# A change to a kernel

A Trainium2 kernel in raw Bass. Each change is traced through the code before it is run; then its result is given, and at the end why.

## The inputs

From the reference program:

~~~python
kernel_name = 'mk_adj_ffn_d1_adj_r2_12a894'
_drawn_inputs = setup_inputs
def setup_inputs(seed: int=0):
    np.random.seed(seed)
    _w = jnp.asarray
    def _rec_inputs():
        import jax
        import jax.numpy as jnp
        _gk = jax.random.key(seed)
        x = -0.0005207 + 1.001 * jax.random.normal(jax.random.fold_in(_gk, 1), (4096, 128), jnp.float32)
        _a = jax.random.bernoulli(jax.random.fold_in(_gk, 2), 0.00195312, (4096, 4096))
        _af = _a.astype(jnp.float32)
        adj = _af
        return (x, adj)
    x, adj = _rec_inputs()
    def _L0_gnn_setup():
        import jax, jax.numpy as jnp
        import numpy as np
        N, M, D = (4096, 4096, 128)
        GAMMA = 0.1
        NEG = -9000000000000000.0
        XAVIER_GAIN = 1.414
        key = jax.random.key(seed)
        k1, k2, k3, k4, k5 = jax.random.split(key, 5)
        input1 = jax.random.normal(k1, (N, D), dtype=jnp.float32)
        input2 = jax.random.normal(k2, (M, D), dtype=jnp.float32)
        adj = (jax.random.uniform(k3, (N, M)) < 0.004).astype(jnp.float32)
        std = XAVIER_GAIN * float(np.sqrt(2.0 / (D + 1)))
        a1 = jax.random.normal(k4, (D, 1), dtype=jnp.float32) * std
        a2 = jax.random.normal(k5, (D, 1), dtype=jnp.float32) * std
        return {'input1': input1, 'input2': input2, 'adj': adj, 'a1': a1, 'a2': a2}
    _L0_gnn_all = _L0_gnn_setup()
    _L0_gnn_in = {k: v for k, v in _L0_gnn_all.items() if k in ('input2', 'a1', 'a2')}
    del _L0_gnn_all
    def _L0_ffn_setup():
        import jax, jax.numpy as jnp
        import numpy as np
        IN_CH = 128
        OUT_CH = 128
        key = jax.random.key(seed)
        kx, kw, kb = jax.random.split(key, 3)
        x = jax.random.normal(kx, (8, 2048, IN_CH), dtype=jnp.float32)
        bound = 1.0 / np.sqrt(IN_CH)
        weight = jax.random.uniform(kw, (OUT_CH, IN_CH), dtype=jnp.float32, minval=-bound, maxval=bound)
        bias = jax.random.uniform(kb, (OUT_CH,), dtype=jnp.float32, minval=-bound, maxval=bound)
        return {'x': x, 'weight': weight, 'bias': bias}
    _L0_ffn_all = _L0_ffn_setup()
    _L0_ffn_in = {k: v for k, v in _L0_ffn_all.items() if k in ('weight', 'bias')}
    del _L0_ffn_all
    return {'x': x, 'adj': adj, 'L0_gnn_input2': _L0_gnn_in['input2'], 'L0_gnn_a1': _L0_gnn_in['a1'], 'L0_gnn_a2': _L0_gnn_in['a2'], 'L0_ffn_weight': _L0_ffn_in['weight'], 'L0_ffn_bias': _L0_ffn_in['bias']}
def setup_inputs(seed=0):
    import zlib
    import numpy as np
    out = dict(_drawn_inputs(seed))
    spreads = {}
    factors = {'L0_ffn_bias': 3.466}
    for name, (base, spread) in spreads.items():
        noise = np.random.default_rng([zlib.crc32(name.encode()), seed]).standard_normal(out[name].shape)
        drawn = base * np.exp(spread * noise) if base else spread * noise
        out[name] = jnp.asarray(drawn.astype(out[name].dtype))
    for name, factor in factors.items():
        out[name] = (out[name] * factor).astype(out[name].dtype)
    return out
~~~

## The kernel

This version passes the check below. Parts that the changes do not touch are left out, as marked.

~~~python
from contextlib import ExitStack
from math import log
import concourse.bass as bass
from concourse import mybir
ALU = mybir.AluOpType
ACT = mybir.ActivationFunctionType
AX = mybir.AxisListType
F32 = mybir.dt.float32
F16 = mybir.dt.float16
I32 = mybir.dt.int32
BF16 = mybir.dt.bfloat16
P = 128
N, M, D = 4096, 4096, 128
TILES = 2
CHUNK = TILES * P
CHUNKS = N // CHUNK
JT = M // P
QUARTERS = 4
QJ = JT // QUARTERS
BUFS = 4
WC = D + 1
EPS = 1e-5
SLOPE = 0.2
GAMMA = 0.1
WSCALE = 4096.0
LOSCALE = 2048.0
STEEP = -1e30
TINY = 1e-30
EPI = 7
PRE = 7
S2_RANGE = 17.0
RANGE_AT = CHUNKS - 2
IN2_LIMIT = 65000.0
IN2_FLOOR = 16.0
NEG = 9e15
GEN = 31
PAIRED = [*range(3, CHUNKS - 4), CHUNKS - 3]
SPREAD = 5
AHEAD = 3
def gnn_ffn(nc, x, adj, in2, a_pair, w_t, bias, s1_rows, out):
    with ExitStack() as ctx:
        def sb(name, shape, dt):
            return ctx.enter_context(nc.sbuf_tensor(name, shape, dt))
        def ps(name, shape, dt):
            return ctx.enter_context(nc.psum_tensor(name, shape, dt))
        def sem(name):
            return ctx.enter_context(nc.semaphore(name))
        adj_all = sb("adj_all", [P, BUFS, JT, CHUNK], BF16)
        adj_b = [adj_all[:, b, :, :] for b in range(BUFS)]
        stage = adj_all[:, 2:4, :, :].rearrange("p f a b -> p (f a b)").bitcast(F32).rearrange(
            "p (q r) -> p q r", q=QUARTERS)
        plus = [sb(f"plus{b}", [P, JT, CHUNK], BF16) for b in range(2)]
        minus = [sb(f"minus{b}", [P, JT, CHUNK], BF16) for b in range(2)]
        steep = sb("steep", [P, 2, QJ, CHUNK], BF16)
        weights = [sb(f"weights_{k}", [P, JT * 2 * WC], F16) for k in "yuv"]
        w_y, w_u, w_v = [w[:, :].rearrange("p (t a b) -> p t a b", a=2, b=WC) for w in weights]
        in2_f = plus[1][:, :, :].rearrange("p a b -> p (a b)").bitcast(F32).rearrange(
            "p (t d) -> p t d", d=D)
# ... lines 59 to 63 left out
        xn = late[:, 0, :].rearrange("p (t d) -> p t d", d=D)
        xn_t = late[:, 1, :]
        x1_bias = late[:, 2, :].rearrange("p (t d) -> p t d", d=D)
        o_buf = [late[:, 3 + b, :] for b in range(2)]
# ... lines 68 to 71 left out
        wt_sb = sb("wt_sb", [P, D], F32)
# ... lines 73 to 99 left out
        lin2 = [[sb(f"lin2_{b}_{t}", [P, D], F32) for t in range(TILES)] for b in range(AHEAD)]
        zc = [sb(f"zc{t}", [P, 3], F32) for t in range(TILES)]
        deg = [[sb(f"deg{b}_{t}", [P, 1], F32) for t in range(TILES)] for b in range(AHEAD)]
        x1 = [sb(f"x1_{b}", [P, TILES, D], F32) for b in range(2)]
        post_st = sb("post_st", [P, TILES, 6], F32)
        post_mv = sb("post_mv", [P, TILES, 2], F32)
        post_var = sb("post_var", [P, TILES], F32)
        post_rstd = sb("post_rstd", [P, TILES], F32)
        in2_top = sb("in2_top", [P, QUARTERS], F32)
        range_col = sb("range_col", [P, 8], F32)
        outside = sb("outside", [1, 1], I32)
        acc_y = [ps(f"acc_y{t}", [P, 512], F32) for t in range(TILES)]
        acc_u = [ps(f"acc_u{t}", [P, 512], F32) for t in range(TILES)]
        acc_v = [ps(f"acc_v{t}", [P, 512], F32) for t in range(TILES)]
        turned = ps("turned", [P, 512], F32)
        small = ps("small", [P, 512], F32)
        xnt_ps = turned[:, 0:CHUNK]
        ffn_ps = small[:, 0:CHUNK]
        spread_ps = small[:, CHUNK:2 * CHUNK]
        a_row = late[0:1, 0, :]
        a_ps = turned[:, 0:2 * D]
        outside_ps = small[0:1, CHUNK:CHUNK + 1]
        def as_f32(buf):
            return buf[:, :, :].rearrange("p a b -> p (a b)").bitcast(F32).rearrange(
                "p (q r) -> p q r", q=2)
        halves = [as_f32(plus[0]), as_f32(plus[1])]
        gen_e = [halves[q // 2][:, q % 2, :] for q in range(QUARTERS)]
        halves_m = [as_f32(minus[0]), as_f32(minus[1])]
        gen_mask = [halves_m[q // 2][:, q % 2, :] for q in range(QUARTERS)]
        gen_in2 = weights[0][:, :].bitcast(F32).rearrange(
            "p (t d) -> p t d", d=WC)
        gen_max = weights[2][:, :].bitcast(F32)[:, 0:QUARTERS * CHUNK]
        gen_mcol = post_var
        g_ps = acc_v[1][:, 0:P]
        g_bc_ps = acc_v[1][:, P:P + 1]
        in2_landed = [sem(f"in2_landed{q}") for q in range(QUARTERS)]
        a_landed = sem("a_landed")
        a_spread = sem("a_spread")
        a_ready = sem("a_ready")
        ffn_w_landed = sem("ffn_w_landed")
        adj_landed = [[sem(f"adj_landed{b}_{q}") for q in range(QUARTERS)] for b in range(BUFS)]
        xpre_landed = [sem(f"xpre_landed{b}") for b in range(2)]
        xres_landed = [sem(f"xres_landed{b}") for b in range(2)]
# ... lines 143 to 184 left out
        plus_ready = sem("plus_ready")
        minus_ready = sem("minus_ready")
        u_done = sem("u_done")
        tile_done = sem("tile_done")
# ... lines 189 to 192 left out
        y_left = sem("y_left")
        tile_left = sem("tile_left")
        post_stats = sem("post_stats")
        post_moments = sem("post_moments")
        post_pool = sem("post_pool")
        xn_ready = sem("xn_ready")
        xn_turned = sem("xn_turned")
        xnt_ready = sem("xnt_ready")
        ffn_done = sem("ffn_done")
        x1b_ready = sem("x1b_ready")
        out_ready = sem("out_ready")
        def cols(tile):
            return slice(tile * P, (tile + 1) * P)
        def run_slots(slot):
            for c in range(CHUNKS):
                slot(c, c % BUFS)
        def landed(n, b):
            return 16 * (n // 2 + 1)
        def s1_in(n, b):
            return 16 * ((n - b) // 2 - (SPREAD - b + 1) // 2 + 1)
        def adj_in(n, f):
            return 16 * (n // BUFS + 1)
        def inner(c):
            return c >= 1
        def y_chunk(c):
            if c == CHUNKS - 3:
                return CHUNKS - 1
            return c + AHEAD if c + AHEAD < CHUNKS - 1 else None
        def ahead(c, k):
            return c + k < CHUNKS
        def wait_apart(eng, signal, value):
            eng.wait_ge(signal, value)
            eng.sem_inc(waits_apart)
        def range_left(eng):
            eng.wait_ge(outside_ready, 1)
            return eng.value_load(outside[0:1, 0:1], min_val=0, max_val=P)
        block = ctx.enter_context(nc.Block())
        @block.sync
        def _(sp):
            def load_res(n, b):
                sp.wait_ge(y_left, 2 * n - 2)
                sp.dma_start(x_res[b][:, :, :], x[n]).then_inc(xres_landed[b], 16)
            def store_s1(n, b):
                if n < SPREAD:
                    sp.wait_ge(s1_ready, n + 1)
                    sp.dma_start(s1_rows[n:n + 1, :], s1_bc[b][0:1, :]).then_inc(s1_stored[b], 16)
                else:
                    sp.wait_ge(pre_pool, PRE * n + 3)
                    sp.dma_start(s1_rows[n].rearrange("(t p) -> p t", p=P), pre_s1[b][:, :],
                                 allow_slow_non_contiguous=True).then_inc(s1_stored[b], 16)
                    sp.wait_ge(s1_stored[b], landed(n, b))
                    sp.wait_ge(steep_done, 4 * n - 4)
                    sp.dma_start(s1_bc[b][:, :], s1_rows[n].partition_broadcast(P)).then_inc(s1_landed[b], 16)
# ... lines 246 to 296 left out
        def _(pool):
# ... lines 298 to 303 left out
            def load_adj(n, quarters=range(QUARTERS)):
                for q in quarters:
                    nc.gpsimd.dma_start(
                        adj_b[n % BUFS][:, q * QJ:(q + 1) * QJ, :].rearrange("p a b -> p (a b)"),
                        adj[n, q]).then_inc(adj_landed[n % BUFS][q], 16)
# ... lines 309 to 352 left out
            def factor_columns():
# ... lines 354 to 362 left out
                nc.gpsimd.tensor_tensor(b_rest[:, :], b_lifted[:, :], w_u[:, :, 0, D],
                                        ALU.subtract).then_inc(lifted, 1)
                nc.gpsimd.tensor_tensor(w_v[:, :, 1, D], d_lifted[:, :], w_v[:, :, 0, D],
                                        ALU.subtract).then_inc(factor_cols, 1)
                pool.wait_ge(lifted, 5)
                nc.gpsimd.tensor_scalar(w_u[:, :, 1, D], b_rest[:, :], LOSCALE, 1.0, ALU.mult, ALU.mult)\
# ... lines 369 to 380 left out
            for c in range(CHUNKS):
# ... lines 382 to 386 left out
                if c + BUFS < CHUNKS:
                    pool.wait_ge(y_done, 2 * c + 2)
                    pool.wait_ge(minus_ready, 4 * c + 4)
                    load_adj(c + BUFS)
                if c + 2 < CHUNKS:
                    factors(c + 2, b, False)
            def last_rstd(n, t):
                wait_apart(pool, post_moments, TILES * n + t + 1)
                nc.gpsimd.tensor_scalar(post_var[:, t:t + 1], post_mv[:, t, 1:2], EPS, None,
                                        ALU.add).then_inc(post_pool, 1)
                pool.wait_ge(post_pool, 2 * n + 2 * t + 1)
                nc.gpsimd.tensor_tensor(post_rstd[:, t:t + 1], post_var[:, t:t + 1], neg_half[:, t:t + 1],
                                        ALU.pow).then_inc(post_pool, 1)
            def last_bias(n, t, b):
                wait_apart(pool, epi_step, EPI * (2 * n + t) + EPI)
                nc.gpsimd.tensor_tensor(x1_bias[:, t, :], x1[b][:, t, :], bias_bc[:, :], ALU.add)\
                    .then_inc(x1b_ready, 1)
            last = CHUNKS - 1
            last_rstd(last, 0)
            pool.wait_ge(out_ready, last)
            last_bias(last, 0, last % 2)
            last_bias(last, 1, last % 2)
            last_rstd(last, 1)
            with pool.If(range_left(pool) != 0):
                with pool.Fori(0, CHUNKS) as n:
                    wait_apart(pool, gen_step, GEN * n + 23)
                    nc.gpsimd.tensor_scalar(post_var[:, :], post_mv[:, :, 1], EPS, None,
                                            ALU.add).then_inc(gen_step, 1)
                    pool.wait_ge(gen_step, GEN * n + 24)
                    nc.gpsimd.tensor_tensor(post_rstd[:, :], post_var[:, :], neg_half[:, :],
                                            ALU.pow).then_inc(gen_step, 1)
        @block.scalar
        def _(act):
            def sign_tests(n, q, b):
                h = q % 2
                if q >= 2 or n >= 1:
                    act.wait_ge(plus_ready, 4 * n + q - 1)
                for k in range(QJ):
                    jt = q * QJ + k
                    ins = nc.scalar.activation(steep[:, h, k, :], s1_bc[b][:, :], ACT.Relu,
                                               bias=steep_s2[:, jt:jt + 1], scale=STEEP)
                ins.then_inc(steep_done, 1)
            def exps(n, b):
                act.wait_ge(pre_pool, PRE * (n + 1))
                if n >= 2:
                    act.wait_ge(tile_left, 2 * n - 2)
                nc.scalar.activation(ac[b][:, :, :], ac_arg[b][:, :, :], ACT.Exp).then_inc(ac_ready, 1)
            def numerator(n, t, b):
                act.wait_ge(u_done, 2 * n + t + 1)
                act.wait_ge(ac_ready, n + 1)
                nc.scalar.activation(num[t][:, :], acc_u[t][:, 0:WC], ACT.Copy,
                                     scale=ac[b][:, 0, t:t + 1]).then_inc(num_ready, 1)
            def copy_spread(n, b):
                act.wait_ge(s1_spread, n + 1)
                if n >= 2:
                    act.wait_ge(steep_done, 4 * n - 4)
                    act.wait_ge(plus_ready, 4 * n - 4)
                    act.wait_ge(s1_stored[b], landed(n, b) - 16)
                nc.scalar.activation(s1_bc[b][:, :], spread_ps, ACT.Copy).then_inc(s1_ready, 1)
            def copy_turned(n):
                act.wait_ge(xn_turned, n + 1)
                if inner(n):
                    act.wait_ge(ffn_done, n)
                nc.scalar.activation(xn_t, xnt_ps, ACT.Copy).then_inc(xnt_ready, 1)
            act.wait_ge(a_spread, 1)
            nc.scalar.activation(a1_bc[:, :], a_ps[:, 0:D], ACT.Copy).then_inc(a_ready, 1)
# ... lines 453 to 457 left out
            def high_u(q):
                act.wait_ge(u_val, q + 1)
                nc.scalar.activation(w_u[:, q * QJ:(q + 1) * QJ, 0, 0:D], val_u[q % 2], ACT.Copy,
                                     scale=1.0 / LOSCALE).then_inc(u_high, 1)
            def high_v(q):
                act.wait_ge(v_val, q + 1)
                nc.scalar.activation(w_v[:, q * QJ:(q + 1) * QJ, 0, 0:D], val_v[q % 2], ACT.Copy,
                                     scale=WSCALE).then_inc(v_high, 1)
            def value_v(q):
                if q >= 2:
                    act.wait_ge(v_low, q - 1)
                for k in range(QJ):
                    jt = q * QJ + k
                    ins = nc.scalar.activation(val_v[q % 2][:, k, :], in2_f[:, jt, :], ACT.Copy,
                                               scale=bd[:, 1, jt:jt + 1])
                ins.then_inc(v_val, 1)
# ... lines 474 to 481 left out
            act.wait_ge(bd_ready, 1)
            for q in range(QUARTERS):
                value_v(q)
                if q == 2:
                    sign_tests(0, 2, 0)
                high_u(q)
                high_v(q)
            sign_tests(0, 3, 0)
            copy_spread(1, 1)
            exps(0, 0)
            def slot(c, f):
                b = f % 2
                def prepare(q):
                    if ahead(c, 1):
                        if q == 0 and c + 1 < SPREAD:
                            act.wait_ge(s1_ready, c + 2)
                        elif q == 0:
                            act.wait_ge(s1_landed[1 - b], s1_in(c + 1, 1 - b))
                        sign_tests(c + 1, q, 1 - b)
                order = [0, 1, "first", "second", 2, 3, "copies"] if c == 0 else \
                    [0, 1, "first", "second", "copies", 2, 3] if c == 1 else \
                    [0, 1, "first", "second", 2, "copies", 3] if c in PAIRED else \
                    [0, 1, "first", 2, 3, "second", "copies"] if ahead(c, 1) else \
                    ["first", "copies", "second"]
                for step in order:
                    if step == "copies":
                        if c + 2 < SPREAD:
                            copy_spread(c + 2, b)
                        if inner(c):
                            copy_turned(c - 1)
                    elif step == "first":
                        numerator(c, 0, b)
                    elif step == "second":
                        numerator(c, 1, b)
                    else:
                        prepare(step)
                    if step == 3 and ahead(c, 1):
                        exps(c + 1, 1 - b)
            run_slots(slot)
            for t in range(TILES):
                act.wait_ge(xn_turned, CHUNKS + t)
                if t == 0:
                    act.wait_ge(ffn_done, CHUNKS - 1)
                nc.scalar.activation(xn_t[:, cols(t)], xnt_ps[:, cols(t)], ACT.Copy).then_inc(xnt_ready, 1)
            with act.If(range_left(act) != 0):
                with act.Fori(0, CHUNKS) as n:
# ... lines 528 to 532 left out
        def _(pe):
            def turn(n):
                pe.wait_ge(xn_ready, n + 1)
                if inner(n):
                    pe.wait_ge(xnt_ready, n)
                for t in range(TILES):
                    ins = nc.tensor.transpose(xnt_ps[:, cols(t)], xn[:, t, :], ident[:, :])
                ins.then_inc(xn_turned, 1)
            def spread(n, b):
                pe.wait_ge(pre_pool, PRE * n + 3)
                if n >= 1:
                    pe.wait_ge(s1_ready, n)
                if n >= 4:
                    pe.wait_ge(out_ready, n - 3)
                for t in range(TILES):
                    ins = nc.tensor.matmul(spread_ps[:, cols(t)], pre_s1[b][:, t:t + 1].to_broadcast([P, P]),
                                           ident[:, :], start=True, stop=True)
                ins.then_inc(s1_spread, 1)
            def linear(n):
                pe.wait_ge(xnt_ready, n + 1)
                pe.wait_ge(s1_ready, min(n + 4, SPREAD))
                if inner(n):
                    pe.wait_ge(out_ready, n)
                if n == RANGE_AT:
                    pe.wait_ge(range_step, 5)
                    nc.tensor.matmul(outside_ps, range_col[:, 6:7], ones[:, 0:1],
                                     start=True, stop=True).then_inc(outside_summed, 1)
                for t in range(TILES):
                    ins = nc.tensor.matmul(ffn_ps[:, cols(t)], xn_t[:, cols(t)], wt_sb[:, :],
                                           start=True, stop=True)
                ins.then_inc(ffn_done, 1)
            def quarter(acc, left, right, t, q, width=2 * WC):
                for jt in range(q * QJ, (q + 1) * QJ):
                    ins = nc.tensor.matmul(acc[:, 0:width], left[:, jt, cols(t)],
                                           right[:, jt, :, :].rearrange("p a b -> p (a b)")[:, 0:width],
                                           start=(jt == 0), stop=(jt == JT - 1))
                return ins
            def pair(acc, left, right, q, width=2 * WC):
                ends = [None] * TILES
                for jt in range(q * QJ, (q + 1) * QJ):
                    for t in range(TILES):
                        ends[t] = nc.tensor.matmul(acc[t][:, 0:width], left[:, jt, cols(t)],
                                                   right[:, jt, :, :].rearrange("p a b -> p (a b)")[:, 0:width],
                                                   start=(jt == 0), stop=(jt == JT - 1))
                return ends
            def product(acc, left, right, t, ready, c):
                for q in range(QUARTERS):
                    if t == 0:
                        pe.wait_ge(ready, 4 * c + q + 1)
                    ins = quarter(acc, left, right, t, q)
                return ins
            def masked_pair(acc, left, right, ready, signal, c):
                for q in range(QUARTERS):
                    pe.wait_ge(ready, 4 * c + q + 1)
                    ends = pair(acc, left, right, q)
                for ins in ends:
                    ins.then_inc(signal, 1)
            def y_pair(n, f):
                pe.wait_ge(y_left, 2 * n)
                for q in range(QUARTERS):
                    pe.wait_ge(adj_landed[f][q], adj_in(n, f))
                    ends = pair(acc_y, adj_b[f], w_y, q, WC + D)
                for ins in ends:
                    ins.then_inc(y_done, 1)
            def y_quarter(n, q):
                if n and q == 0:
                    pe.wait_ge(y_left, 2 * n)
                pe.wait_ge(adj_landed[n][q], 16)
                ends = pair(acc_y, adj_b[n], w_y, q, WC + D)
                if q == QUARTERS - 1:
                    for ins in ends:
                        ins.then_inc(y_done, 1)
            def masked_quarter(n, q):
                pe.wait_ge(plus_ready, 4 * n + q + 1)
                if not n:
                    pe.wait_ge(u_low, q + 1)
                if n and q == 0:
                    for t in range(TILES):
                        pe.wait_ge(tile_left, t + 1)
                        quarter(acc_u[t], plus[n], w_u, t, q)
                else:
                    ends = pair(acc_u, plus[n], w_u, q)
                if q == QUARTERS - 1:
                    for ins in ends:
                        ins.then_inc(u_done, 1)
                pe.wait_ge(minus_ready, 4 * n + q + 1)
                if not n:
                    pe.wait_ge(v_low, q + 1)
                ends = pair(acc_v, minus[n], w_v, q)
                if q == QUARTERS - 1:
                    for ins in ends:
                        ins.then_inc(tile_done, 1)
            def warm(count):
                for _ in range(count):
                    nc.tensor.matmul(acc_v[0][:, 0:P], ident[:, :], ones[:, :], start=True, stop=True)
            pe.wait_ge(consts_ready, 1)
            pe.wait_ge(a_landed, 16)
            nc.tensor.matmul(a_ps, ones[0:1, :], a_row, start=True, stop=True).then_inc(a_spread, 1)
            warm(12)
            spread(0, 0)
# ... lines 633 to 635 left out
            pe.wait_ge(smax_ready, 1)
            nc.tensor.transpose(g_ps[0:1, :], s2_max[:, :], ident[:, :]).then_inc(smax_turned, 1)
            pe.wait_ge(top_ready, 1)
            nc.tensor.matmul(g_bc_ps, ones[0:1, :], top[0:1, :], start=True, stop=True).then_inc(top_spread, 1)
            for q in range(1, QUARTERS):
                pe.wait_ge(wy_ready, q + 1)
# ... lines 642 to 645 left out
            pe.wait_ge(g_ready, 1)
            pe.wait_ge(factor_cols, 2)
            masked_quarter(0, 0)
            y_quarter(1, 3)
            masked_quarter(0, 1)
            spread(1, 1)
            y_quarter(2, 0)
            y_quarter(2, 1)
            masked_quarter(0, 2)
            y_quarter(2, 2)
            y_quarter(2, 3)
            masked_quarter(0, 3)
            for q in range(QUARTERS):
                y_quarter(3, q)
            spread(2, 0)
            def slot(c, f):
                b = f % 2
                if not inner(c):
                    return
                if not ahead(c, 1):
                    pe.wait_ge(tile_left, 2 * c - 1)
                    product(acc_u[0], plus[b], w_u, 0, plus_ready, c).then_inc(u_done, 1)
                    product(acc_v[0], minus[b], w_v, 0, minus_ready, c).then_inc(tile_done, 1)
                    turn(c - 1)
                    pe.wait_ge(tile_left, 2 * c)
                    product(acc_u[1], plus[b], w_u, 1, plus_ready, c).then_inc(u_done, 1)
                    linear(c - 1)
                    for q in range(QUARTERS - 1):
                        quarter(acc_v[1], minus[b], w_v, 1, q)
                    turn_tile(0)
                    quarter(acc_v[1], minus[b], w_v, 1, QUARTERS - 1).then_inc(tile_done, 1)
                    return
                if c == 1:
                    for q in range(QUARTERS):
                        masked_quarter(1, q)
                    spread(3, 1)
                    pe.wait_ge(ffn_w_landed, 32)
                    turn(0)
                elif c in PAIRED:
                    pe.wait_ge(tile_left, 2 * c)
                    masked_pair(acc_u, plus[b], w_u, plus_ready, u_done, c)
                    if c + 2 < SPREAD:
                        spread(c + 2, b)
                    turn(c - 1)
                    masked_pair(acc_v, minus[b], w_v, minus_ready, tile_done, c)
                    y_pair(y_chunk(c), y_chunk(c) % BUFS)
                    linear(c - 1)
                    return
                else:
                    for t in range(TILES):
                        pe.wait_ge(tile_left, 2 * c + t - 1)
                        product(acc_u[t], plus[b], w_u, t, plus_ready, c).then_inc(u_done, 1)
                        if t == 1:
                            if c + 2 < SPREAD:
                                spread(c + 2, b)
                            turn(c - 1)
                        product(acc_v[t], minus[b], w_v, t, minus_ready, c).then_inc(tile_done, 1)
                if y_chunk(c) is not None:
                    y_pair(y_chunk(c), y_chunk(c) % BUFS)
                linear(c - 1)
            def turn_tile(t):
                pe.wait_ge(xn_ready, CHUNKS + t)
                if t == 0:
                    pe.wait_ge(xnt_ready, CHUNKS - 1)
                nc.tensor.transpose(xnt_ps[:, cols(t)], xn[:, t, :], ident[:, :]).then_inc(xn_turned, 1)
            def linear_tile(t):
                pe.wait_ge(xnt_ready, CHUNKS + t)
                if t == 0:
                    pe.wait_ge(out_ready, CHUNKS - 1)
                nc.tensor.matmul(ffn_ps[:, cols(t)], xn_t[:, cols(t)], wt_sb[:, :],
                                 start=True, stop=True).then_inc(ffn_done, 1)
            run_slots(slot)
            linear_tile(0)
            turn_tile(1)
            linear_tile(1)
            with pe.If(range_left(pe) != 0):
                pe.wait_ge(gen_ones, 1)
                with pe.Fori(0, CHUNKS) as n:
                    pe.wait_ge(gen_step, GEN * n + 8)
                    for t in range(TILES):
                        ins = nc.tensor.transpose(turned[:, cols(t)], gen_max[:, cols(t)], ident[:, :])
                    ins.then_inc(gen_step, 1)
                    pe.wait_ge(gen_step, GEN * n + 11)
                    nc.tensor.matmul(small[:, 0:CHUNK], ones[:, :], late[:, 0, :],
                                     start=True, stop=True).then_inc(gen_step, 1)
                    pe.wait_ge(gen_step, GEN * n + 15)
                    for acc, left in ((acc_u, gen_e), (acc_y, [stage[:, q, :] for q in range(QUARTERS)])):
                        for t in range(TILES):
                            for jt in range(JT):
                                k = (jt % QJ) * CHUNK + t * P
                                ins = nc.tensor.matmul(acc[t][:, 0:WC], left[jt // QJ][:, k:k + P],
# ... lines 737 to 748 left out
        def _(dve):
# ... lines 750 to 766 left out
            def masks(n, q, b, f):
                qs = slice(q * QJ, (q + 1) * QJ)
                dve.wait_ge(adj_landed[f][q], adj_in(n, f))
                dve.wait_ge(steep_done, 4 * n + q + 1)
                nc.vector.tensor_tensor(plus[b][:, qs, :], adj_b[f][:, qs, :], steep[:, q % 2, :, :],
                                        ALU.is_gt).then_inc(plus_ready, 1)
                dve.wait_ge(plus_ready, 4 * n + q + 1)
                nc.vector.tensor_tensor(minus[b][:, qs, :], adj_b[f][:, qs, :], plus[b][:, qs, :],
                                        ALU.subtract).then_inc(minus_ready, 1)
            def linear_part(n, t, b):
                g = 2 * n + t
# ... lines 778 to 781 left out
                if n >= AHEAD:
                    dve.wait_ge(tile_left, g + 1 - 2 * AHEAD)
                nc.vector.scalar_tensor_tensor(out=x_res[b][:, t, :], in0=acc_y[t][:, 0:D], scalar=y_scale,
                                               in1=x_res[b][:, t, :], op0=ALU.mult,
                                               op1=ALU.add).then_inc(lin_step, 1)
                nc.vector.tensor_scalar(deg[n % AHEAD][t][:, :], acc_y[t][:, D:WC], GAMMA, None,
                                        ALU.mult).then_inc(lin_step, 1)
                dve.wait_ge(lin_step, 2 * g + 2)
                nc.vector.scalar_tensor_tensor(out=lin2[n % AHEAD][t][:, :], in0=acc_y[t][:, WC:WC + D], scalar=y_scale,
                                               in1=x_res[b][:, t, :], op0=ALU.mult,
                                               op1=ALU.add).then_inc(y_left, 1)
            def epilogue(n, t, b):
                g = 2 * n + t
                def after(step):
                    dve.wait_ge(epi_step, EPI * g + step)
                dve.wait_ge(num_ready, g + 1)
                nc.vector.scalar_tensor_tensor(out=num2[t][:, :], in0=acc_u[t][:, WC:2 * WC],
                                               scalar=ac[b][:, 1, t:t + 1], in1=num[t][:, :],
                                               op0=ALU.mult, op1=ALU.add).then_inc(epi_step, 1)
                after(1)
                dve.wait_ge(tile_done, g + 1)
                nc.vector.scalar_tensor_tensor(out=num[t][:, :], in0=acc_v[t][:, 0:WC],
                                               scalar=ac[b][:, 2, t:t + 1], in1=num2[t][:, :],
                                               op0=ALU.mult, op1=ALU.add).then_inc(epi_step, 1)
                after(2)
                nc.vector.scalar_tensor_tensor(out=num2[t][:, :], in0=acc_v[t][:, WC:2 * WC],
                                               scalar=ac[b][:, 2, t:t + 1], in1=num[t][:, :],
                                               op0=ALU.mult, op1=ALU.add).then_inc(epi_step, 1)
                after(3)
                nc.vector.tensor_scalar(zc[t][:, 0:1], num2[t][:, D:WC], TINY, None, ALU.max).then_inc(epi_step, 1)
                after(4)
                nc.vector.reciprocal(zc[t][:, 1:2], zc[t][:, 0:1]).then_inc(epi_step, 1)
                after(5)
                nc.vector.tensor_tensor(zc[t][:, 2:3], zc[t][:, 1:2], deg[n % AHEAD][t][:, :], ALU.mult).then_inc(epi_step, 1)
                after(6)
                dve.wait_ge(y_left, g + 1)
                nc.vector.scalar_tensor_tensor(out=x1[b][:, t, :], in0=num2[t][:, 0:D], scalar=zc[t][:, 2:3],
                                               in1=lin2[n % AHEAD][t][:, :], op0=ALU.mult, op1=ALU.add)\
                    .then_inc(epi_step, 1)
                after(7)
                nc.vector.bn_stats(post_st[:, t, :], x1[b][:, t, :]).then_inc(tile_left, 1)
            def post_start(n):
                if inner(n):
                    wait_apart(dve, post_pool, 2 * n)
                wait_apart(dve, tile_left, 2 * n + 2)
                for t in range(TILES):
                    nc.vector.bn_aggr(post_mv[:, t, :], post_st[:, t, :]).then_inc(post_moments, 1)
            def post_end(n, b):
                dve.wait_ge(post_pool, 2 * n + 2)
                dve.wait_ge(post_moments, 2 * n + 2)
                if inner(n):
                    dve.wait_ge(xn_turned, n)
                for t in range(TILES):
                    ins = nc.vector.tensor_scalar(xn[:, t, :], x1[b][:, t, :], post_mv[:, t, 0:1],
                                                  post_rstd[:, t:t + 1], ALU.subtract, ALU.mult)
                ins.then_inc(xn_ready, 1)
            def finish(n, b):
                dve.wait_ge(ffn_done, n + 1)
                dve.wait_ge(x1b_ready, n + 1)
                if n >= 2:
                    dve.wait_ge(out_stored[b], 16 * (n // 2))
                if n == RANGE_AT:
                    dve.wait_ge(outside_summed, 1)
                    nc.vector.tensor_copy(outside[:, :], outside_ps).then_inc(outside_ready, 1)
                nc.vector.tensor_tensor(o_buf[b], ffn_ps, late[:, 2, :],
                                        ALU.add).then_inc(out_ready, 1)
            def range_check(q):
                nc.vector.tensor_reduce(in2_top[:, q:q + 1], w_y[:, q * QJ:(q + 1) * QJ, 0, 0:D], AX.XY, ALU.max,
# ... lines 850 to 871 left out
            def low_y(q):
                qs = slice(q * QJ, (q + 1) * QJ)
                dve.wait_ge(wy_high, q + 1)
                nc.vector.scalar_tensor_tensor(out=w_y[:, qs, 1, 0:D], in0=in2_f[:, qs, :], scalar=WSCALE,
                                               in1=w_y[:, qs, 0, 0:D], op0=ALU.mult,
                                               op1=ALU.subtract).then_inc(wy_ready, 1)
            pre_start(0, 0)
            dve.wait_ge(a_ready, 2)
# ... lines 880 to 891 left out
            def value_u(q):
                qs = slice(q * QJ, (q + 1) * QJ)
                if q >= 2:
                    dve.wait_ge(u_low, q - 1)
                nc.vector.scalar_tensor_tensor(
                    out=val_u[q % 2], in0=in2_f[:, qs, :], scalar=WSCALE * LOSCALE,
                    in1=bd[:, 0, qs].unsqueeze(2).to_broadcast([P, QJ, D]),
                    op0=ALU.mult, op1=ALU.mult).then_inc(u_val, 1)
            def low_u(q):
                qs = slice(q * QJ, (q + 1) * QJ)
                dve.wait_ge(u_high, q + 1)
                dve.wait_ge(u_val, q + 1)
                nc.vector.scalar_tensor_tensor(out=w_u[:, qs, 1, 0:D], in0=w_u[:, qs, 0, 0:D], scalar=-LOSCALE,
                                               in1=val_u[q % 2], op0=ALU.mult, op1=ALU.add).then_inc(u_low, 1)
            def low_v(q):
                qs = slice(q * QJ, (q + 1) * QJ)
                dve.wait_ge(v_high, q + 1)
                dve.wait_ge(v_val, q + 1)
                nc.vector.scalar_tensor_tensor(out=w_v[:, qs, 1, 0:D], in0=val_v[q % 2], scalar=WSCALE,
                                               in1=w_v[:, qs, 0, 0:D], op0=ALU.mult,
                                               op1=ALU.subtract).then_inc(v_low, 1)
            dve.wait_ge(s2_ready, QUARTERS)
            nc.vector.tensor_reduce(s2_max[:, :], s2[:, :], AX.X, ALU.max).then_inc(smax_ready, 1)
            nc.vector.tensor_scalar(steep_s2[:, QJ:JT], s2[:, QJ:JT], STEEP, None, ALU.mult).then_inc(s2_signs, 1)
            low_y(1)
            dve.wait_ge(smax_turned, 1)
# ... lines 918 to 921 left out
            nc.vector.tensor_scalar(bd_arg[:, 0, :], s2[:, :], g_col[:, 0:1], None,
                                    ALU.subtract).then_inc(bd_arg_ready, 1)
            nc.vector.tensor_scalar(bd_arg[:, 1, :], s2[:, :], g_col[:, 0:1], SLOPE,
                                    ALU.subtract, ALU.mult).then_inc(bd_arg_ready, 1)
            low_y(2)
            low_y(3)
# ... lines 928 to 944 left out
            def slot(c, f):
                b = f % 2
                if inner(c) and y_chunk(c - 1) is not None:
                    for t in range(TILES):
                        linear_part(y_chunk(c - 1), t, y_chunk(c - 1) % 2)
                if inner(c):
                    if c >= 2:
                        finish(c - 2, b)
                    post_end(c - 1, 1 - b)
                if not inner(c):
                    dve.wait_ge(u_low, QUARTERS)
                    dve.wait_ge(v_low, QUARTERS)
                    masks(1, 0, 1, 1)
                    for t in range(TILES):
                        linear_part(2, t, 0)
                if ahead(c, 2):
                    pre_start(c + 2, b)
                if c >= RANGE_AT - QUARTERS and c < RANGE_AT:
                    range_check(c - RANGE_AT + QUARTERS)
                if not ahead(c, 1):
                    epilogue(c, 0, b)
                    last_moments(c, 0)
                    last_normal(c, 0, b)
                    finish(c - 1, 1 - b)
                    epilogue(c, 1, b)
                    last_moments(c, 1)
                    last_finish(c, 0, b)
                    last_normal(c, 1, b)
                    last_finish(c, 1, b)
                    return
                order = ["first", "second", 1, 2, 3] if c == 0 else \
                    [0, 1, 2, "first", "second", 3] if c in PAIRED else \
                    [0, 1, "first", 2, 3, "second"]
                for step in order:
                    if step == "first":
                        epilogue(c, 0, b)
                    elif step == "second":
                        epilogue(c, 1, b)
                    elif ahead(c, 1):
                        masks(c + 1, step, 1 - b, (f + 1) % BUFS)
                post_start(c)
            def last_moments(n, t):
                if t == 0:
                    wait_apart(dve, post_pool, 2 * n)
                wait_apart(dve, tile_left, 2 * n + t + 1)
                nc.vector.bn_aggr(post_mv[:, t, :], post_st[:, t, :]).then_inc(post_moments, 1)
            def last_normal(n, t, b):
                dve.wait_ge(post_pool, 2 * n + 2 * t + 2)
                dve.wait_ge(post_moments, 2 * n + t + 1)
                if t == 0:
                    dve.wait_ge(xn_turned, n)
                nc.vector.tensor_scalar(xn[:, t, :], x1[b][:, t, :], post_mv[:, t, 0:1],
                                        post_rstd[:, t:t + 1], ALU.subtract, ALU.mult).then_inc(xn_ready, 1)
            def last_finish(n, t, b):
                dve.wait_ge(ffn_done, n + t + 1)
                dve.wait_ge(x1b_ready, n + t + 1)
                if t == 0:
                    dve.wait_ge(out_stored[b], 16 * (n // 2))
                nc.vector.tensor_tensor(o_buf[b][:, cols(t)], ffn_ps[:, cols(t)], x1_bias[:, t, :],
                                        ALU.add).then_inc(out_ready, 1)
            run_slots(slot)
            with dve.If(range_left(dve) != 0):
                dve.wait_ge(gen_weights, 16)
                nc.vector.memset(gen_in2[:, :, D:WC], 1.0).then_inc(gen_ones, 1)
                with dve.Fori(0, CHUNKS) as n:
                    quarters = range(QUARTERS)
                    def after(step):
                        dve.wait_ge(gen_step, GEN * n + step)
                    dve.wait_ge(gen_loaded, 16 * 6 * n + 16 * 6)
                    for jt in range(JT):
                        k = (jt % QJ) * CHUNK
                        ins = nc.vector.tensor_scalar(gen_e[jt // QJ][:, k:k + CHUNK], s1_bc[0][:, :],
                                                      s2[:, jt:jt + 1], None, ALU.add)
                    ins.then_inc(gen_step, 1)
                    after(1)
                    for q in quarters:
                        ins = nc.vector.scalar_tensor_tensor(out=gen_e[q], in0=gen_e[q], scalar=SLOPE, in1=gen_e[q],
                                                             op0=ALU.mult, op1=ALU.max)
                    ins.then_inc(gen_step, 1)
                    after(2)
                    for q in quarters:
# ... lines 1026 to 1054 left out
                    after(12)
                    nc.vector.tensor_copy(s1_bc[1][:, :], small[:, 0:CHUNK]).then_inc(gen_step, 1)
                    after(13)
                    for q in quarters:
# ... lines 1059 to 1097 left out
                    after(27)
                    nc.vector.tensor_copy(xn_t, xnt_ps).then_inc(gen_step, 1)
                    after(29)
                    for t in range(TILES):
# ... lines 1102 to 1104 left out
                    nc.vector.tensor_tensor(o_buf[0], ffn_ps, late[:, 2, :],
                                            ALU.add).then_inc(gen_step, 1)
def kernel(x, adj, L0_gnn_input2, L0_gnn_a1, L0_gnn_a2, L0_ffn_weight, L0_ffn_bias):
    import numpy as np
# ... lines 1109 to 1122 left out
    aps = [nc.dram_tensor(name, a.shape, F32, kind="ExternalInput").ap() for name, a in arrays.items()]
    s1_rows = nc.dram_tensor("s1_rows", (CHUNKS, CHUNK), F32, kind="Internal").ap()
    out = nc.dram_tensor("out", (CHUNKS, P, TILES * D), F32, kind="ExternalOutput").ap()
# ... lines 1126 to 1129 left out
~~~

## The check

Each version is built for the chip and then run in the instruction-level simulator with its race detector on. The run must end, and the outputs must be finite and agree with the reference within bounds. A version can fail by a data race, a semaphore race, a deadlock, NaN or inf, wrong values, a read of memory that it has not written, or a refusal by the build. The simulator fills memory that was never written with NaN and refuses most reads of bytes that still belong to an earlier tile. The race detector takes semaphore waits and drains, with what follows from them, as order. Queue order serves between TensorE's matmuls and transposes, except in the row-tile case below; on another engine it does not order a compute instruction's write after an earlier compute instruction's read, whatever the distance. It also counts as data races, when nothing orders them, two engines on one PSUM bank and 32-partition quadrant, reads included; two matmuls from different row tiles of one tiling mode into one bank and quadrant; and two Pool instructions in which different Q7 cores both read or both write the same 16 partitions, the cores being counted from each operand's start partition. A wait on an engine's compute instruction covers its earlier compute instructions. Most reads of SBUF or PSUM bytes last written under another tensor's name are refused, padding included.

## Change 1, to the kernel above

~~~diff
--- before.py
+++ after.py
@@ -34,7 +34,6 @@
 IN2_FLOOR = 16.0
 NEG = 9e15
 GEN = 31
-PAIRED = [*range(3, CHUNKS - 4), CHUNKS - 3]
 SPREAD = 5
 AHEAD = 3
 def gnn_ffn(nc, x, adj, in2, a_pair, w_t, bias, s1_rows, out):
@@ -118,6 +117,7 @@
         spread_ps = small[:, CHUNK:2 * CHUNK]
         a_row = late[0:1, 0, :]
         a_ps = turned[:, 0:2 * D]
+        last_ps = [small[:, 0:P], acc_y[1][:, 0:P]]
         outside_ps = small[0:1, CHUNK:CHUNK + 1]
         def as_f32(buf):
             return buf[:, :, :].rearrange("p a b -> p (a b)").bitcast(F32).rearrange(
@@ -500,7 +500,6 @@
                         sign_tests(c + 1, q, 1 - b)
                 order = [0, 1, "first", "second", 2, 3, "copies"] if c == 0 else \
                     [0, 1, "first", "second", "copies", 2, 3] if c == 1 else \
-                    [0, 1, "first", "second", 2, "copies", 3] if c in PAIRED else \
                     [0, 1, "first", 2, 3, "second", "copies"] if ahead(c, 1) else \
                     ["first", "copies", "second"]
                 for step in order:
@@ -581,12 +580,19 @@
                         pe.wait_ge(ready, 4 * c + q + 1)
                     ins = quarter(acc, left, right, t, q)
                 return ins
-            def masked_pair(acc, left, right, ready, signal, c):
+            def both(t, b, c):
                 for q in range(QUARTERS):
-                    pe.wait_ge(ready, 4 * c + q + 1)
-                    ends = pair(acc, left, right, q)
-                for ins in ends:
-                    ins.then_inc(signal, 1)
+                    pe.wait_ge(plus_ready, 4 * c + q + 1)
+                    pe.wait_ge(minus_ready, 4 * c + q + 1)
+                    for jt in range(q * QJ, (q + 1) * QJ):
+                        last_u = nc.tensor.matmul(acc_u[t][:, 0:2 * WC], plus[b][:, jt, cols(t)],
+                                                  w_u[:, jt, :, :].rearrange("p a b -> p (a b)"),
+                                                  start=(jt == 0), stop=(jt == JT - 1))
+                        last_v = nc.tensor.matmul(acc_v[t][:, 0:2 * WC], minus[b][:, jt, cols(t)],
+                                                  w_v[:, jt, :, :].rearrange("p a b -> p (a b)"),
+                                                  start=(jt == 0), stop=(jt == JT - 1))
+                last_u.then_inc(u_done, 1)
+                last_v.then_inc(tile_done, 1)
             def y_pair(n, f):
                 pe.wait_ge(y_left, 2 * n)
                 for q in range(QUARTERS):
@@ -664,8 +670,7 @@
                     return
                 if not ahead(c, 1):
                     pe.wait_ge(tile_left, 2 * c - 1)
-                    product(acc_u[0], plus[b], w_u, 0, plus_ready, c).then_inc(u_done, 1)
-                    product(acc_v[0], minus[b], w_v, 0, minus_ready, c).then_inc(tile_done, 1)
+                    both(0, b, c)
                     turn(c - 1)
                     pe.wait_ge(tile_left, 2 * c)
                     product(acc_u[1], plus[b], w_u, 1, plus_ready, c).then_inc(u_done, 1)
@@ -681,25 +686,13 @@
                     spread(3, 1)
                     pe.wait_ge(ffn_w_landed, 32)
                     turn(0)
-                elif c in PAIRED:
-                    pe.wait_ge(tile_left, 2 * c)
-                    masked_pair(acc_u, plus[b], w_u, plus_ready, u_done, c)
+                else:
+                    for t in range(TILES):
+                        pe.wait_ge(tile_left, 2 * c + t - 1)
+                        both(t, b, c)
                     if c + 2 < SPREAD:
                         spread(c + 2, b)
                     turn(c - 1)
-                    masked_pair(acc_v, minus[b], w_v, minus_ready, tile_done, c)
-                    y_pair(y_chunk(c), y_chunk(c) % BUFS)
-                    linear(c - 1)
-                    return
-                else:
-                    for t in range(TILES):
-                        pe.wait_ge(tile_left, 2 * c + t - 1)
-                        product(acc_u[t], plus[b], w_u, t, plus_ready, c).then_inc(u_done, 1)
-                        if t == 1:
-                            if c + 2 < SPREAD:
-                                spread(c + 2, b)
-                            turn(c - 1)
-                        product(acc_v[t], minus[b], w_v, t, minus_ready, c).then_inc(tile_done, 1)
                 if y_chunk(c) is not None:
                     y_pair(y_chunk(c), y_chunk(c) % BUFS)
                 linear(c - 1)
@@ -712,7 +705,9 @@
                 pe.wait_ge(xnt_ready, CHUNKS + t)
                 if t == 0:
                     pe.wait_ge(out_ready, CHUNKS - 1)
-                nc.tensor.matmul(ffn_ps[:, cols(t)], xn_t[:, cols(t)], wt_sb[:, :],
+                else:
+                    pe.wait_ge(y_left, 2 * CHUNKS)
+                nc.tensor.matmul(last_ps[t], xn_t[:, cols(t)], wt_sb[:, :],
                                  start=True, stop=True).then_inc(ffn_done, 1)
             run_slots(slot)
             linear_tile(0)
@@ -964,16 +959,15 @@
                 if not ahead(c, 1):
                     epilogue(c, 0, b)
                     last_moments(c, 0)
-                    last_normal(c, 0, b)
+                    last_centre(c, 0, b)
                     finish(c - 1, 1 - b)
                     epilogue(c, 1, b)
                     last_moments(c, 1)
+                    last_centre(c, 1, b)
                     last_finish(c, 0, b)
-                    last_normal(c, 1, b)
                     last_finish(c, 1, b)
                     return
                 order = ["first", "second", 1, 2, 3] if c == 0 else \
-                    [0, 1, 2, "first", "second", 3] if c in PAIRED else \
                     [0, 1, "first", 2, 3, "second"]
                 for step in order:
                     if step == "first":
@@ -988,20 +982,21 @@
                     wait_apart(dve, post_pool, 2 * n)
                 wait_apart(dve, tile_left, 2 * n + t + 1)
                 nc.vector.bn_aggr(post_mv[:, t, :], post_st[:, t, :]).then_inc(post_moments, 1)
-            def last_normal(n, t, b):
-                dve.wait_ge(post_pool, 2 * n + 2 * t + 2)
+            def last_centre(n, t, b):
                 dve.wait_ge(post_moments, 2 * n + t + 1)
                 if t == 0:
                     dve.wait_ge(xn_turned, n)
-                nc.vector.tensor_scalar(xn[:, t, :], x1[b][:, t, :], post_mv[:, t, 0:1],
-                                        post_rstd[:, t:t + 1], ALU.subtract, ALU.mult).then_inc(xn_ready, 1)
+                nc.vector.tensor_scalar(xn[:, t, :], x1[b][:, t, :], post_mv[:, t, 0:1], None,
+                                        ALU.subtract).then_inc(xn_ready, 1)
             def last_finish(n, t, b):
                 dve.wait_ge(ffn_done, n + t + 1)
                 dve.wait_ge(x1b_ready, n + t + 1)
                 if t == 0:
                     dve.wait_ge(out_stored[b], 16 * (n // 2))
-                nc.vector.tensor_tensor(o_buf[b][:, cols(t)], ffn_ps[:, cols(t)], x1_bias[:, t, :],
-                                        ALU.add).then_inc(out_ready, 1)
+                dve.wait_ge(post_pool, 2 * n + 2 * t + 2)
+                nc.vector.scalar_tensor_tensor(out=o_buf[b][:, cols(t)], in0=last_ps[t],
+                                               scalar=post_rstd[:, t:t + 1], in1=x1_bias[:, t, :],
+                                               op0=ALU.mult, op1=ALU.add).then_inc(out_ready, 1)
             run_slots(slot)
             with dve.If(range_left(dve) != 0):
                 dve.wait_ge(gen_weights, 16)
~~~

### Trace

1. The diff, in order.
   - `PAIRED` is deleted, with its ACT and DVE slot orders.
   - `last_ps = [small[:, 0:P], acc_y[1][:, 0:P]]` is new.
   - `masked_pair` becomes `both(t, b, c)`, which interleaves acc_u[t] and acc_v[t] matmuls and increments `u_done` and `tile_done`.
   - The last PE slot uses `both(0, b, c)`. Chunks 2..14 use `both` twice, then spread and turn.
   - `linear_tile` writes `last_ps[t]`; t=1 also waits `y_left >= 32`.
   - `last_normal` becomes `last_centre`, which only subtracts and has no post_pool wait. The last slot is reordered.
   - `last_finish` waits post_pool and multiplies by `post_rstd`.

2. `both` and accumulation. Do two interleaved groups clear each other's written-bits? acc_u[t] and acc_v[t] are separate [P, 512] F32 tensors of 2 KiB per partition, each one bank. The Trainium skill's PSUM page limits a start matmul's clearing to its own bank and the quadrants written. At jt=0 each group starts in its own bank; at jt=31 each stops. Width 258 fits 512. The groups are separate.

3. Signals of `both`. `last_u.then_inc(u_done, 1)` sits on the jt=31 acc_u matmul, after which only last_v, in another bank, follows for this t. Counts at c=2 are u_done 5 and 6, tile_done 5 and 6. ACT waits `2 * n + t + 1` = 5 and 6, and the epilogue waits g+1 = 5 and 6. The counts agree.

4. Reuse of the accumulators. At c=2, t=0, PE waits tile_left 3, which is epilogue(1,0); t=1 waits 4. Each bn_stats increment follows DVE's reads of acc_u[t] and acc_v[t], and num_ready covers the ACT read. At c=8 the waits are 15 and 16; at c=14 they are 27 and 28. At c=15, `both(0, ...)` follows tile_left 29 and the t=1 products follow 30. While t=1 is being written, the epilogue of t=0 reads only the t=0 banks.

5. Operand readiness. `both` waits plus_ready and minus_ready up to 4c+4, so t=1 and the last slot's unwaited quarters are covered. Do masks(c+1) overwrite plus[1-b] while PE reads it? Its last masked readers were chunk c-1, and epilogue(c-1,1) waited tile_done 2c. DVE passes that before slot c, for both buffers.

6. Does the uniform order deadlock? Take c=8.
   - DVE: linear_part(10) needs y_pair(10) from PE slot 7. finish(6) needs linear(6), and post_end(7) needs turn(6), both from PE slot 7. Then come masks(9,0), masks(9,1), and epilogue(8,0).
   - ACT: sign tests 0 and 1 wait plus_ready 35 and 36, already reached. numerator(8,0) needs PE's first `both`, whose masks(8) came in DVE slot 7. Tests 2 and 3 wait 37 and 38, from masks(9,0) and masks(9,1).
   - PE: the second `both` needs tile_left 16, from slot 7. turn(7) needs xn_ready 8. y_pair(11) needs y_left 22, given by linear_part(10). linear(7) needs xnt_ready 8 from ACT "copies" and out_ready 7 from finish(6).
   
   Each wait points to earlier work, so no cycle closes.

7. Edge c=2. spread(4) now follows both tiles. It waits s1_ready 4, from ACT slot 1, and out_ready 1, from finish(0). copy_spread(4) runs in ACT's final "copies" and raises s1_ready to 5 before copy_turned(1); linear(1) wants min(5,5). spread writes `small` after finish(0) has read it. At c=13, `y_chunk` gives 15 and the y_left wait is 30, met after chunk 14's parts in DVE slot 12. At c=14 it gives None.

8. exps moves ahead of the second numerator for formerly paired chunks. exps(c+1) writes ac[1-b] after tile_left 2c, when epilogue(c-1) has finished with it. numerator(c,1) reads ac[b]. The two touch different tensors.

9. Centring. `post_end` had formed (x1-mean)*rstd; the last chunk now forms x1-mean, multiplies by the weight, then by a per-row rstd. Output partitions are rows, because xn_t supplies the stationary columns. `post_rstd[:, t:t+1]` therefore scales the correct row, and the bias is outside the product. The value is algebraically unchanged.

10. Waits lost with last_normal. last_centre(15,0) reads post_mv after post_moments 31 and writes xn after xn_turned 15. last_centre(15,1) waits 32; its xn tile was released by the same turn(14). x1 is covered by tile_left 31 or 32. Does bn_aggr for t=1 collide with Pool's late read of post_mv? last_rstd(15,0) reads only `post_mv[:, 0, 1:2]`, and chunk 14's Pool use was closed by post_pool 30. Pool writes post_rstd[:,0] only after post_moments 31, past post_end(14)'s read.

11. New rstd waits. Pool raises post_pool from 30 to 32 for t=0 and to 34 for t=1. last_finish waits 32 and 34. Pool's order is last_rstd 0, out_ready 15, bias 0, bias 1, last_rstd 1. DVE supplies finish(14), epilogue(15,1) and post_moments 32 before last_finish(15,0), so Pool never depends on last_finish.

12. The tail of PE. turn_tile(0) waits xn_ready 16; ACT copies after ffn_done 15 and gives xnt_ready 16. linear_tile(0) also waits out_ready 15, so finish(14) has left `small`. turn_tile(1) waits xn_ready 17, now raised before last_finish(0). It writes `turned`, whose first ACT read was closed by xnt_ready 16. linear_tile(1) can overlap DVE's read of `small`; does it share that bank? It writes acc_y[1], so it does not.

13. Who else holds acc_y[1]? The last y chunk is 15, issued at c=13. Its linear_part at DVE slot 14 brings y_left to 32 = 2*CHUNKS on its last acc_y[1] read. PE waits exactly that. The start matmul writes all 128 columns that DVE reads after ffn_done 17. The fallback rewrites acc_y only after gen_step signals that DVE makes after last_finish.

14. Operand legality. last_finish takes one PSUM tensor, an SBUF [P,1] scalar and an SBUF tensor, and writes fp32 SBUF. last_centre has one scalar and one operation. The output count stays 17 after both finishes, so unseen store waits keep their numbers. Parts of post and pre_start are not printed; nothing is inferred from them.

15. Weighing. The riskiest new access is linear_tile(1) into acc_y[1] beside DVE's read of `small`. `pe.wait_ge(y_left, 2 * CHUNKS)` and the separate bank close it. The early centring is closed by post_moments and xn_turned, the late scaling by post_pool. No fault was found in the printed lines, and the forecast is a pass.

Verdict before the run: it passes the check (chance of passing: 88 in 100).

### Result

The version passed the check. It also gave the right result on a Trainium2 chip.

## Why change 1 passed

A near version failed with a data race:

~~~text
PsumBankConflict: PSUM bank conflict (core 0): PE WRITE(small) and the earlier DVE READ(small) both use PSUM bank 7, partitions 0-31, and nothing orders them: the earlier instruction is DVE instruction #758 and engine PE is only synchronized with DVE instructions through #757.
[cut]
~~~

From that version to this one:

~~~diff
--- before.py
+++ after.py
@@ -118,4 +118,5 @@
         a_row = late[0:1, 0, :]
         a_ps = turned[:, 0:2 * D]
+        last_ps = [small[:, 0:P], acc_y[1][:, 0:P]]
         outside_ps = small[0:1, CHUNK:CHUNK + 1]
         def as_f32(buf):
@@ -705,5 +706,7 @@
                 if t == 0:
                     pe.wait_ge(out_ready, CHUNKS - 1)
-                nc.tensor.matmul(ffn_ps[:, cols(t)], xn_t[:, cols(t)], wt_sb[:, :],
+                else:
+                    pe.wait_ge(y_left, 2 * CHUNKS)
+                nc.tensor.matmul(last_ps[t], xn_t[:, cols(t)], wt_sb[:, :],
                                  start=True, stop=True).then_inc(ffn_done, 1)
             run_slots(slot)
@@ -992,5 +995,5 @@
                     dve.wait_ge(out_stored[b], 16 * (n // 2))
                 dve.wait_ge(post_pool, 2 * n + 2 * t + 2)
-                nc.vector.scalar_tensor_tensor(out=o_buf[b][:, cols(t)], in0=ffn_ps[:, cols(t)],
+                nc.vector.scalar_tensor_tensor(out=o_buf[b][:, cols(t)], in0=last_ps[t],
                                                scalar=post_rstd[:, t:t + 1], in1=x1_bias[:, t, :],
                                                op0=ALU.mult, op1=ALU.add).then_inc(out_ready, 1)
~~~

The change moves the second tile's centring ahead of `last_finish(c, 0, b)` (the first tile's was already ahead of it), so the second tile's transpose, copy and `linear_tile(1)` no longer wait for DVE's first final read. In the near version both tiles' products went to `ffn_ps`, that is, to `small`. PE could then write the second half while DVE still read the first. The columns are disjoint, but the bank and quadrants are the same. The message reports exactly this kind of pair: a PE write and an earlier DVE read of `small` in bank 7, with PE synchronized only through the DVE instruction before the read. The pair is `linear_tile(1)` against the read in `last_finish` for tile 0: PE's wait for `xn_ready` 17, in `turn_tile(1)`, reaches DVE only through `last_centre(c, 1, b)`, the compute instruction just before that read.

Here `last_ps = [small[:, 0:P], acc_y[1][:, 0:P]]` sends the second product to another bank, and both the matmul and the read use `last_ps[t]`. The new bank's earlier reader is the `linear_part` of chunk 15. `pe.wait_ge(y_left, 2 * CHUNKS)` waits for 32, the increment on its last read. The deciding rule, one bank and quadrant across engines whatever the columns, is in the check, the message and the Trainium skill's PSUM page.

In the old order `last_normal(c, 1, b)` came after `last_finish(c, 0, b)`, and its `xn_ready` increment, a wait on which covers earlier DVE work, protected the shared bank.

The trace in hindsight. The forecast was right. Steps 12 and 13 decided it: they name the overlap of the second final matmul with DVE's read of `small`, the separate bank, and the count of 32 that frees `acc_y[1]`. Step 7 recounts correctly: `y_chunk(11)` is 14, so chunk 14's parts run in DVE slot 12 and bring `y_left` to 30, and `y_chunk(12)` and `y_chunk(14)` are None, so chunk 15 is issued only once. Step 9 is false in one name: for the last chunk it was `last_normal`, not `post_end`, that had formed (x1-mean)*rstd, and `post_end` still forms it for the other chunks. The algebra of that step holds. Step 14 rests partly on store waits not printed. The pass settles the doubts on deadlock and on the late scaling by `post_rstd`.

To carry over. When a reordering lets PE write a second tile's product before another engine has read the first, check whether both halves share a PSUM bank and quadrant. If one is moved to a reused bank, check that a wait covers that bank's last reader.
